# A change to a kernel

A Trainium2 kernel in raw Bass. Each change is traced through the code before it is run; then its result is given, and at the end why.

## The inputs

The reference program's inputs, by name, type and shape:

~~~text
L0_attn_hidden_states: float32 [1, 1024, 512]
L0_attn_in_proj_w: float32 [18560, 512]
L0_attn_conv_w: float32 [10240, 1, 4]
L0_attn_conv_b: float32 [10240]
L0_attn_dt_bias: float32 [128]
L0_attn_A_log: float32 [128]
L0_attn_D: float32 [128]
L0_attn_norm_w: float32 [8192]
L0_attn_out_proj_w: float32 [512, 8192]
L0_ffn_w_gate: float32 [1376, 512]
L0_ffn_w_up: float32 [1376, 512]
L0_ffn_w_down: float32 [512, 1376]
~~~

## The kernel

This version passes the check below. Parts that the changes do not touch are left out, as marked.

~~~python
from contextlib import ExitStack
import numpy as np
import concourse.bass as bass
from concourse import mybir
from concourse.alu_op_type import AluOpType as ALU
F32 = mybir.dt.float32
F32R = mybir.dt.float32r
ACT = mybir.ActivationFunctionType
TOK = 1024
DIM = 512
KT = DIM // 128
HEADS, HEAD_P, GROUPS, STATE = 128, 64, 8, 128
INTER = HEADS * HEAD_P
CHUNK = 128
NCH = TOK // CHUNK
HSTEPS = 2 * GROUPS
HH = HEADS // HSTEPS
HC = HH * HEAD_P
XT = HC // 128
SLOTS = HSTEPS * NCH
CONV_TILES = (INTER + 2 * GROUPS * STATE) // 128
DT_TILE = CONV_TILES
FF = 1376
FT = (FF + 127) // 128
FFN_TILE = DT_TILE + 1
# ... lines 26 to 34 stand in the diff
    last_d = nc.dram_tensor("last_scratch", (1, NCH * HEADS), F32, kind="Internal").ap()
    tabs_d = nc.dram_tensor("tables_scratch", (HSTEPS, 128, 4 * NCH * HH), F32, kind="Internal").ap()
    e_last_d = nc.dram_tensor("chunk_decay_scratch", (HSTEPS, 128, NCH * HH), F32, kind="Internal").ap()
    outer = ExitStack()
    with outer:
        names = (
            "x_in0 x_in1 unit_in0 unit_in1 cw_in small_in raw_in tab_in0 tab_in1 abc_in0 abc_in1 d_in acs_out last_out last_in tabs_out "
            "cw_half neg_a ident ident_ready stats eps_var rstd xn xn_t xt_h xt_l mhalf "
            "unit_h unit_l unit_ready tap0 tap tanh_u unit_done bc_copied "
# ... lines 44 to 50 stand in the diff
            return stack.enter_context(nc.sbuf_tensor(name, shape, dt))
        acc = sb(outer, "acc", [128, NCH, DIM])
        ssq = sb(outer, "ssq", [128, SLOTS])
        ident = sb(outer, "ident", [128, 128])
        mhalf = sb(outer, "mhalf", [128, NCH])
        unit_raw = sb(outer, "unit_raw", [128, KT, 128])
        unit_wh = [sb(outer, f"unit_wh{i}", [128, KT, 128], F32R) for i in range(2)]
        unit_wl = [sb(outer, f"unit_wl{i}", [128, KT, 128], F32R) for i in range(2)]
        xt_h = sb(outer, "xt_h", [128, KT, TOK], F32R)
        xt_l = sb(outer, "xt_l", [128, KT, TOK], F32R)
        bn = sb(outer, "bn", [128, NCH, 6])
        mv = sb(outer, "mv", [128, NCH, 2])
        veps = sb(outer, "veps", [128, NCH])
        rstd = sb(outer, "rstd", [128, NCH])
# ... lines 65 to 70 left out
        psum = outer.enter_context(nc.psum_tensor("psum", [128, 8, 512], F32))
        prod = psum[:, 0:2, :].rearrange("p b n -> p (b n)")
        mamba(nc, sem, sb, locals())
        ffn(nc, sb, locals())
def mamba(nc, sem, sb, o):
    acc, ssq, ident, mhalf, unit_raw, unit_wh, unit_wl = (o[k] for k in ("acc", "ssq", "ident", "mhalf", "unit_raw", "unit_wh", "unit_wl"))
    xt_h, xt_l, bn, mv, veps, rstd, psum, prod = (o[k] for k in ("xt_h", "xt_l", "bn", "mv", "veps", "rstd", "psum", "prod"))
# ... lines 78 to 89 left out
    with inner:
        def t(name, shape, dt=F32):
            return sb(inner, name, shape, dt)
        xch = [xch0, t("xch1", [128, XT, TOK])]
        bc = t("bc", [128, 2, TOK])
# ... lines 95 to 100 left out
        cw = t("cw", [128, CONV_TILES, 5])
        tabs = [t(f"tabs{i}", [128, 5, NCH, HH]) for i in range(2)]
        dskip = [t(f"dskip{i}", [128, HH]) for i in range(2)]
        abc = [t(f"abc{i}", [128, HH, CHUNK]) for i in range(2)]
        lm = [t(f"lm{i}", [128, HH, CHUNK]) for i in range(2)]
        gb = t("gb", [128, 2, 128])
        xtok = t("xtok", [128, HC])
        xdt = t("xdt", [128, HC])
        xdec = t("xdec", [128, HC])
# ... lines 110 to 112 left out
        zg = t("zg", [128, HC])
# ... lines 114 to 117 left out
        raws = [unit_raw[:, :, :], xskip[:, :].rearrange("p (k n) -> p k n", k=KT)]
        xin = acc
        soft, a_dt = lm[0][:, :, :], lm[1][:, :, :]
        p_prod3 = prod.rearrange("p (c l) -> p c l", c=NCH)
        cum = abc[0][:, :, :]
        last_bc = abc[1][:, :, :].rearrange("p h l -> p (h l)").rearrange("p (c h) -> p c h", c=NCH)
        tab_stage = xch[1][:, :, :].rearrange("p a n -> p (a n)").rearrange(
            "p (s k c h) -> p s k c h", s=HSTEPS, k=4, c=NCH)
# ... lines 126 to 137 stand in the diff
            return ap.unsqueeze(2).to_broadcast([128, HH, HEAD_P])
        def unit_no(g, half, i):
            return PRE + 10 * g + 5 * half + i
        def unit_tile(g, half, i):
            hs = 2 * g + half
            if i < XT:
                return (hs + 1) * XT + i
            return HSTEPS * XT + GROUPS * half + g + 1
        def unit_dst(half, i):
            return xch[1 - half][:, i, :] if i < XT else bc_next[:, half, :]
        def units(half, last):
            return 0 if last and half else (XT if last else XT + 1)
        PRE_TILES = [DT_TILE, 0, 1, 2, 3, HSTEPS * XT, HSTEPS * XT + GROUPS]
        PRE_DST = [None] + [xch[0][:, i, :] for i in range(XT)] + [bc[:, 0, :], bc[:, 1, :]]
# ... lines 152 to 167 left out
        def skip_added(eng, hs, m, c):
            if c == 0:
                eng.wait_ge(sem["y"], m + 1)
            else:
                eng.wait_ge(sem["y_sum"], 7 * hs + c)
        def groups(eng, group):
            group(0, True, False)
            with eng.Fori(1, GROUPS - 1) as g:
                group(g, False, False)
            group(GROUPS - 1, False, True)
# ... lines 178 to 187 stand in the diff
            def load_unit(no, tile):
                place = unit_raw_of(no)[0]
                sp.dma_start(raws[place], w_unit[tile, :, :, :]).then_inc(sem[f"unit_in{place}"], 16)
            def load_abc(par, c, h0):
                src = acs_d[c, bass.ds(h0, HH), :].rearrange("h l -> (h l)").partition_broadcast(128)
                sp.dma_start(abc[par][:, :, :].rearrange("p h l -> p (h l)"), src).then_inc(sem[f"abc_in{par}"], 16)
# ... lines 194 to 200 left out
            for i in range(2):
                half_x = slice(i * NCH // 2, (i + 1) * NCH // 2)
                sp.dma_start(xin[:, half_x, :], x.rearrange("(c p) d -> p c d", p=128)[:, half_x, :]).then_inc(sem[f"x_in{i}"], 16)
            load_unit(0, PRE_TILES[0])
            load_unit(1, PRE_TILES[1])
            sp.dma_start(hcol[:, 0:1], dt_bias.rearrange("(h a) -> h a", a=1)).then_inc(sem["small_in"], 16)
# ... lines 207 to 213 stand in the diff
            sp.dma_start(acs_d.rearrange("c h l -> h c l"), cum).then_inc(sem["acs_out"], 16)
            sp.wait_ge(sem["nacs"], 1)
            sp.dma_start(last_d, acs_t[127:128, :, :].rearrange("p c h -> p (c h)")).then_inc(sem["last_out"], 16)
# ... lines 217 to 225 stand in the diff
            sp.dma_start(tabs_d.rearrange("s p n -> p s n"),
                         xch[1][:, :, :].rearrange("p a n -> p (a n)").rearrange("p (s n) -> p s n", s=HSTEPS)
                         ).then_inc(sem["tabs_out"], 16)
            sp.wait_ge(sem["acs_out"], 16)
            sp.wait_ge(sem["dtacs_t"], 2)
            load_abc(0, 0, 0)
            sp.wait_ge(sem["e_last"], 1)
            sp.dma_start(e_last_d.rearrange("s p n -> p s n"),
                         bc_next[:, 0, :].rearrange("p (s n) -> p s n", s=HSTEPS)).then_inc(sem["tabs_out"], 16)
# ... lines 235 to 245 left out
                            sp.dma_start(x1, x.rearrange("(c p) d -> p c d", p=128)).then_inc(sem["f_x"], 16)
# ... lines 247 to 270 left out
        def _(pool):
            pool.memset(ident[:, :], 0.0).then_inc(sem["ident"], 1)
            pool.memset(mhalf[:, :], -0.5).then_inc(sem["mhalf"], 1)
            pool.wait_ge(sem["ident"], 1)
# ... lines 275 to 278 left out
            def unit_low(no, buf, prelude):
                pool.wait_ge(sem["unit_h"], no + 1)
                if prelude is None or prelude >= 2:
                    pool.wait_ge(sem["unit_ready"], no - 1)
                low(unit_wl[buf][:, :, :], raws[unit_raw_of(no)[0]], unit_wh[buf][:, :, :], "unit_l")
# ... lines 284 to 287 left out
                pool.sem_inc(sem["waited"], 1)
# ... lines 289 to 299 left out
            def finish_pool(c):
                for k, ready, done, src, dst in ((c - 2, "f_veps", "f_rstd", veps, rstd), (c - 3, "f_veps1", "f_rstd1", veps2, rstd2)):
                    if 0 <= k < NCH:
                        pool.wait_ge(sem[ready], k + 1)
                        pool.tensor_tensor(dst[:, k:k + 1], src[:, k:k + 1], mhalf[:, k:k + 1], ALU.pow).then_inc(sem[done], 1)
            def mask(n, c, filled):
                pool.wait_ge(sem[f"abc_in{c % 2}"], 16 * filled)
                carry_wait()
                a = abc[c % 2][:, :, :]
# ... lines 309 to 311 left out
            for i in range(2):
                hx = slice(i * NCH // 2, (i + 1) * NCH // 2)
                pool.wait_ge(sem["eps_var"], i + 1)
                pool.tensor_tensor(rstd[:, hx], veps[:, hx], mhalf[:, hx], ALU.pow).then_inc(sem["rstd"], 1)
# ... lines 316 to 325 stand in the diff
            mask(0, 0, 1)
            def group(g, first, last):
                for half in range(2):
                    for c in range(NCH):
# ... lines 330 to 333 left out
                        if last and half == 1:
# ... lines 335 to 342 left out
                                               ALU.mult).then_inc(sem["xdec"], 1)
# ... lines 344 to 346 left out
                                           per_head(tb[:, 3, c, :]), ALU.mult).then_inc(sem["xdt"], 1)
# ... lines 348 to 372 left out
            pool.wait_ge(sem["waited"], SLOTS + HSTEPS)
        @block.scalar
        def _(act):
            def unit_high(no, buf, early):
                place, filled = unit_raw_of(no)
                act.wait_ge(sem[f"unit_in{place}"], 16 * filled)
# ... lines 379 to 390 stand in the diff
                act.wait_ge(sem["raw_in"], 16 * (2 * hs + 1))
                act.activation(gate_wh[par][:, k, :], raw[:, k * HC:(k + 1) * HC], ACT.Copy).then_inc(sem["gate_h"], 1)
            def out_high(hs):
                for i in range(XT):
                    act.wait_ge(sem["out_scaled"], XT * hs + i + 1)
                    act.activation(out_wh[:, i, :], raw[:, i * DIM:(i + 1) * DIM], ACT.Copy).then_inc(sem["out_h"], 1)
            def decays(n, c, half, g):
# ... lines 398 to 400 left out
                for h in range(HH):
                    last = act.activation(lm[c % 2][:, h, :], abc[c % 2][:, h, :], ACT.Exp, bias=tabs[half][:, 0, c, h:h + 1])
# ... lines 403 to 409 left out
                act.wait_ge(sem["ztr"], m + 1)
                act.activation(zt_h[:, :, :].rearrange("p a n -> p (a n)"), p_tr, ACT.Copy).then_inc(sem["zh"], 1)
            def finish_act(c):
                k = c - 4
                if 0 <= k < NCH:
                    act.wait_ge(sem["f_xnt"], k + 1)
                    act.activation(xt_h[:, :, k * CHUNK:(k + 1) * CHUNK],
                                   psum[:, k % 2, :].rearrange("p (k n) -> p k n", k=KT), ACT.Copy).then_inc(sem["f_xth"], 1)
            def square(m):
                act.wait_ge(sem["z"], m + 1)
                act.activation(y[:, :], y[:, :], ACT.Square, accum_out=ssq[:, bass.ds(m, 1)]).then_inc(sem["ysq"], 1)
            unit_high(0, 0, True)
            unit_high(1, 1, True)
# ... lines 423 to 429 stand in the diff
                gate_high(0, 0, k)
            act.wait_ge(sem["unit_ready"], 1)
            act.activation(soft, p_prod3, ACT.Identity, bias=hcol[:, 0:1]).then_inc(sem["dt_lin"], 1)
            act.wait_ge(sem["dt_lin"], 1)
            act.activation(a_dt, soft, ACT.Abs).then_inc(sem["dt_abs"], 1)
# ... lines 435 to 456 stand in the diff
            decays(0, 0, 0, 0)
            def group(g, first, last):
                for half in range(2):
                    for c in range(NCH):
# ... lines 461 to 463 left out
                        more = not (last and half)
                        unit = UNIT_SLOTS.index(c) if c in UNIT_SLOTS and UNIT_SLOTS.index(c) < units(half, last) else None
# ... lines 466 to 474 left out
                        if unit is not None:
                            no = unit_no(g, half, unit)
# ... lines 477 to 484 left out
                        if not start:
                            if not (first and half == 0 and c == 1):
                                act.wait_ge(sem["outp"], n - 1)
                            z_high(n - 1)
                        act.wait_ge(sem["gate_ready"], n + 1)
                        if not start:
                            act.wait_ge(sem["ztr"], n)
                        act.activation(zg[:, :], p_gate, ACT.Tanh, scale=0.5).then_inc(sem["gate_tanh"], 1)
# ... lines 493 to 499 stand in the diff
                                act.wait_ge(sem["ydiag"], n)
                            decays(n + 1, (c + 1) % NCH, h2 % 2, g2)
                        if c == 0 and not start:
                            act.wait_ge(sem["outp"], n)
                            out_high(hs)
                        if last and half == 1:
# ... lines 506 to 512 left out
            act.wait_ge(sem["outp"], SLOTS - 1)
# ... lines 514 to 517 left out
        def _(dve):
            def taps(k, w, dst, which, prod=prod):
                for j in which:
                    dve.wait_ge(sem["tap0"], k + 1) if j == 1 else dve.wait_ge(sem["tap"], 3 * k + j - 1)
                    dve.scalar_tensor_tensor(dst[:, j:TOK], prod[:, 0:TOK - j], w[:, 3 - j:4 - j], dst[:, j:TOK],
                                             ALU.mult, ALU.add).then_inc(sem["tap"], 1)
            def silu(k, dst):
                dve.wait_ge(sem["tanh_u"], k + 1)
                dve.scalar_tensor_tensor(dst, th_u[:, :], 1.0, dst, ALU.add, ALU.mult).then_inc(sem["unit_done"], 1)
# ... lines 527 to 531 left out
                        dve.wait_ge(sem["ysq"], m)
                    dve.tensor_tensor(y[:, :], p_ydiag, xskip[:, :], ALU.add).then_inc(sem["y"], 1)
                else:
                    dve.wait_ge(sem["y_sum"], 7 * hs + c)
# ... lines 536 to 540 left out
                dve.wait_ge(sem["zh"], m + 1)
                dve.tensor_tensor(zt_l[:, :, :].rearrange("p a n -> p (a n)"), p_tr,
                                  zt_h[:, :, :].rearrange("p a n -> p (a n)").bitcast(F32), ALU.subtract).then_inc(sem["zl"], 1)
            def add_out(m, c, first_hs):
                dve.wait_ge(sem["outp"], m + 1)
                if first_hs:
                    dve.tensor_copy(acc[:, c, :], p_out).then_inc(sem["acc"], 1)
                else:
                    dve.tensor_tensor(acc[:, c, :], acc[:, c, :], p_out, ALU.add).then_inc(sem["acc"], 1)
            def finish_dve(c):
                k = c - 4
                if 0 <= k < NCH:
                    dve.wait_ge(sem["f_xth"], k + 1)
                    sl = slice(k * CHUNK, (k + 1) * CHUNK)
                    dve.tensor_tensor(xt_l[:, :, sl], psum[:, k % 2, :].rearrange("p (k n) -> p k n", k=KT),
                                      xt_h[:, :, sl].bitcast(F32), ALU.subtract).then_inc(sem["f_xtl"], 1)
                k = c - 3
                if 0 <= k < NCH:
                    dve.wait_ge(sem["f_rstd1"], k + 1)
                    if k >= 2:
                        dve.wait_ge(sem["f_xnt"], k - 1)
                    dve.tensor_scalar(bc_next[:, k % 2, 0:DIM], x1[:, k, :], mv2[:, k, 0:1], rstd2[:, k:k + 1],
                                      ALU.subtract, ALU.mult).then_inc(sem["f_xn"], 1)
                k = c - 2
                if 0 <= k < NCH:
                    dve.wait_ge(sem["f_rstd"], k + 1)
                    dve.tensor_scalar(acc[:, k, :], acc[:, k, :], mv[:, k, 0:1], rstd[:, k:k + 1],
                                      ALU.subtract, ALU.mult).then_inc(sem["f_mix"], 1)
                    dve.wait_ge(sem["f_mix"], k + 1)
                    if k == 0:
                        dve.wait_ge(sem["f_x"], 16)
                    dve.tensor_tensor(x1[:, k, :], x1[:, k, :], acc[:, k, :], ALU.add).then_inc(sem["f_x1"], 1)
                    dve.wait_ge(sem["f_x1"], k + 1)
                    dve.bn_stats(bn[:, k, :], x1[:, k, :]).then_inc(sem["f_stats1"], 1)
                    dve.wait_ge(sem["f_stats1"], 2 * k + 1)
                    dve.bn_aggr(mv2[:, k, :], bn[:, k, :]).then_inc(sem["f_stats1"], 1)
                    dve.wait_ge(sem["f_stats1"], 2 * k + 2)
                    dve.tensor_scalar(veps2[:, k:k + 1], mv2[:, k, 1:2], LN_EPS, None, ALU.add).then_inc(sem["f_veps1"], 1)
                k = c - 1
                if 0 <= k < NCH:
                    dve.wait_ge(sem["ysq"], SLOTS - NCH + k + 1)
                    dve.tensor_reduce(ss[:, k:k + 1], ssq[:, :].rearrange("p (s c) -> p c s", c=NCH)[:, k, :],
                                      mybir.AxisListType.X, ALU.add).then_inc(sem["f_ss"], 1)
                    dve.wait_ge(sem["acc"], SLOTS - NCH + k + 1)
                    dve.bn_stats(bn[:, k, :], acc[:, k, :]).then_inc(sem["f_stats"], 1)
                    dve.wait_ge(sem["f_ss"], 2 * k + 1)
                    dve.tensor_scalar(ss[:, k:k + 1], ss[:, k:k + 1], LN_EPS / INTER, LN_EPS * RMS_EPS,
                                      ALU.mult, ALU.add).then_inc(sem["f_ss"], 1)
                    dve.wait_ge(sem["f_stats"], 2 * k + 1)
                    dve.bn_aggr(mv[:, k, :], bn[:, k, :]).then_inc(sem["f_stats"], 1)
                    dve.wait_ge(sem["f_stats"], 2 * k + 2)
                    dve.wait_ge(sem["f_ss"], 2 * k + 2)
                    dve.tensor_tensor(veps[:, k:k + 1], mv[:, k, 1:2], ss[:, k:k + 1], ALU.add).then_inc(sem["f_veps"], 1)
            for i in range(2):
                cs = range(i * NCH // 2, (i + 1) * NCH // 2)
                dve.wait_ge(sem[f"x_in{i}"], 16)
                for c in cs:
                    dve.bn_stats(bn[:, c, :], xin[:, c, :]).then_inc(sem["stats"], 1)
                for c in cs:
                    dve.wait_ge(sem["stats"], c + 1 + i * NCH // 2)
                    dve.bn_aggr(mv[:, c, :], bn[:, c, :]).then_inc(sem["stats"], 1)
# ... lines 602 to 637 stand in the diff
                              ALU.mult, ALU.mult).then_inc(sem["dt_a"], 1)
            dve.memset(xdt[:, 0:CHUNK], 1.0).then_inc(sem["dt_a"], 1)
            dve.wait_ge(sem["dt_a"], 2)
# ... lines 641 to 667 stand in the diff
                        n = 16 * g + 8 * half + c
                        hs = 2 * g + half
                        start = first and half == 0 and c == 0
                        unit = UNIT_SLOTS.index(c) if c in UNIT_SLOTS and UNIT_SLOTS.index(c) < units(half, last) else None
                        dve.wait_ge(sem["lmat"], n + 1)
                        dve.wait_ge(sem["gb"], n + 1)
                        dve.tensor_tensor(lm[c % 2][:, :, :], lm[c % 2][:, :, :],
                                          gb[:, 0, :].unsqueeze(1).to_broadcast([128, HH, CHUNK]), ALU.mult
                                          ).then_inc(sem["mmat"], 1)
# ... lines 677 to 683 stand in the diff
                            z_low(n - 1)
# ... lines 685 to 700 stand in the diff
                            dve.tensor_tensor(heads(y[:, :]), heads(p_yoff), per_head(tabs[half][:, 1, c, :]),
                                              ALU.mult).then_inc(sem["yoff_e"], 1)
# ... lines 703 to 715 left out
                        if c > 0:
                            dve.wait_ge(sem["xskip"], n + 1)
                            dve.wait_ge(sem["yoff_e"], 7 * hs + c)
                            dve.tensor_tensor(y[:, :], y[:, :], xskip[:, :], ALU.add).then_inc(sem["y_sum"], 1)
                        if 0 < c < NCH - 1:
                            dve.wait_ge(sem["states"], k + 1)
                            dve.wait_ge(sem["s_dec"], 6 * hs + c)
# ... lines 723 to 729 stand in the diff
                            finish_dve(c)
            groups(dve, group)
            dve.wait_ge(sem["outp"], SLOTS - 1)
# ... lines 733 to 736 left out
            dve.wait_ge(sem["ysq"], SLOTS)
            dve.wait_ge(sem["acc"], SLOTS)
        @block.tensor
        def _(pe):
            def product(dst, pairs):
                n = 3 * len(pairs)
                i = 0
                for (lh, ll), (rh, rl) in pairs:
                    for a, b in ((lh, rh), (ll, rh), (lh, rl)):
                        mm = pe.matmul(dst, a, b, start=(i == 0), stop=(i == n - 1))
                        i += 1
                return mm
# ... lines 749 to 757 stand in the diff
                    mm = product(dst[:, sl], [((unit_wh[buf][:, k, :], unit_wl[buf][:, k, :]),
                                                (xt_h[:, k, sl], xt_l[:, k, sl])) for k in range(KT)])
                mm.then_inc(sem["unit_ready"], 1)
            def to_tokens(n, c, par, copies):
                sl = slice(c * CHUNK, (c + 1) * CHUNK)
                for i in range(XT):
                    mm = pe.transpose(p_tr[:, i * 128:(i + 1) * 128], xch[par][:, i, sl], ident[:, :])
                mm.then_inc(sem["xtr"], 1)
# ... lines 766 to 769 left out
            def z_transpose(m):
                pe.wait_ge(sem["z"], m + 1)
                for i in range(XT):
                    mm = pe.transpose(p_tr[:, i * 128:(i + 1) * 128], zg[:, i * 128:(i + 1) * 128], ident[:, :])
                mm.then_inc(sem["ztr"], 1)
            def project_out(m):
                pe.wait_ge(sem["zl"], m + 1)
                product(p_out, [((zt_h[:, i, :], zt_l[:, i, :]), (out_wh[:, i, :], out_wl[:, i, :]))
                                for i in range(XT)]).then_inc(sem["outp"], 1)
            def finish_pe(c):
                k = c - 4
                if 0 <= k < NCH:
                    pe.wait_ge(sem["f_xn"], k + 1)
                    if k >= 2:
                        pe.wait_ge(sem["f_xtl"], k - 1)
                    for i in range(KT):
                        mm = pe.transpose(psum[:, k % 2, i * 128:(i + 1) * 128], bc_next[:, k % 2, i * 128:(i + 1) * 128], ident[:, :])
                    mm.then_inc(sem["f_xnt"], 1)
# ... lines 788 to 803 stand in the diff
            mm.then_inc(sem["dtacs_t"], 1)
# ... lines 805 to 813 stand in the diff
                for half in range(2):
                    for c in range(NCH):
# ... lines 816 to 818 left out
                        more = not (last and half)
                        u = UNIT_SLOTS.index(c) if c in UNIT_SLOTS and UNIT_SLOTS.index(c) < units(half, last) else None
                        sl = slice(c * CHUNK, (c + 1) * CHUNK)
                        def gate():
                            if c == 0:
                                pe.wait_ge(sem["gate_l"], KT * (hs + 1))
# ... lines 825 to 842 left out
                        if c < NCH - 1:
                            k = 7 * hs + c
                            pe.wait_ge(sem["xdec"], k + 1)
                            if not start:
                                pe.wait_ge(sem["s_new"], k)
                            pe.matmul(p_state, gb[:, 1, :], xdec[:, :], start=True, stop=True).then_inc(sem["states"], 1)
                        pe.wait_ge(sem["mmat"], n + 1)
                        pe.wait_ge(sem["xdt"], n + 1)
                        if not start:
                            pe.wait_ge(sem["y"], n)
                        for h in range(HH):
                            hc = slice(h * HEAD_P, (h + 1) * HEAD_P)
                            mm = pe.matmul(p_ydiag[:, hc], lm[c % 2][:, h, :], xdt[:, hc], start=True, stop=True)
# ... lines 856 to 862 stand in the diff
                            to_tokens(n + 1, (c + 1) % NCH, (half + (c + 1) // NCH) % 2,
                                      g + 1 if half == 1 and c == NCH - 1 else None)
                        if last and half == 1:
                            finish_pe(c)
                        if not start:
                            if c == 1:
                                pe.wait_ge(sem["out_l"], XT * (hs + 1))
                            if not (first and half == 0 and c == 1):
                                pe.wait_ge(sem["acc"], n - 1)
                            project_out(n - 1)
            groups(pe, group)
            pe.wait_ge(sem["acc"], SLOTS - 1)
# ... lines 875 to 878 left out
def ffn(nc, sb, o):
    acc, ssq, ident, mhalf, unit_raw, unit_wh, unit_wl = (o[k] for k in ("acc", "ssq", "ident", "mhalf", "unit_raw", "unit_wh", "unit_wl"))
    xt_h, xt_l, bn, mv, veps, rstd, psum = (o[k] for k in ("xt_h", "xt_l", "bn", "mv", "veps", "rstd", "psum"))
    w_unit, w_down, out, x1, main = (o[k] for k in ("w_unit", "w_down", "out", "x1", "sem"))
    NEXT = PRE + 10 * (GROUPS - 1) + XT
    inner = ExitStack()
    with inner:
# ... lines 886 to 891 left out
        sem = {n: inner.enter_context(nc.semaphore(n)) for n in names}
# ... lines 893 to 912 left out
        def _(sp):
            for u in range(UN):
                no = NEXT + u
# ... lines 916 to 928 left out
        def _(pool):
            for j in range(FT):
                if j:
                    for u in (2 * j, 2 * j + 1):
                        no = NEXT + u
# ... lines 934 to 943 left out
        def _(act):
            def unit_high(no):
                u = no - NEXT
                act.wait_ge(sem[f"f_in{u % 2}"], 16 * (u // 2))
                act.wait_ge(main["unit_ready"], no - 1)
                act.activation(unit_wh[no % 2][:, :, :], f_raw[u % 2][:, :, :], ACT.Copy).then_inc(main["unit_h"], 1)
# ... lines 950 to 1027 left out
        def _(pe):
            def down(c, js):
                for j in js:
                    a = q[:, j, c * CHUNK:(c + 1) * CHUNK]
                    pe.matmul(psum[:, (c + 4) % 8, :], a, down_h[:, j, :], start=(j == 0), stop=False)
                    mm = pe.matmul(psum[:, (c + 4) % 8, :], a, down_l[:, j, :], start=False, stop=(j == FT - 1))
                return mm
            for j in range(FT):
                for u, dst in ((0, p_gate(j)), (1, p_up(j))):
                    no = NEXT + 2 * j + u
# ... lines 1038 to 1040 left out
                    for b in range(2):
                        sl = slice(512 * b, 512 * b + 512)
                        for k in range(KT):
# ... lines 1044 to 1046 left out
                            mm = pe.matmul(dst[:, sl], wh, xl, start=False, stop=(k == KT - 1))
# ... lines 1048 to 1086 left out
~~~

## The check

Each version is built for the chip and then run in the instruction-level simulator with its race detector on. The run must end, and the outputs must be finite and agree with the reference within bounds. A version can fail by a data race, a semaphore race, a deadlock, NaN or inf, wrong values, a read of memory that it has not written, or a refusal by the build. The simulator fills memory that was never written with NaN and refuses most reads of bytes that still belong to an earlier tile.

## Change 1, to the kernel above

~~~diff
--- before.py
+++ after.py
@@ -26,9 +26,11 @@
 LN_EPS = 1e-5
 RMS_EPS = 1e-5
 BIG = -1.0e30
-LOG1P_ODD = (17, 15, 13, 11, 9, 7, 5, 3)
+LOG1P = (0.81093022, -0.288527112, 0.132609004, -0.0676876083, 0.0366354813,
+         -0.0205715984, 0.0115760967, -0.00674296332, 0.0052534578, -0.00325637847)
 ROUND = float(2 ** 23)
 PRE = 7
+POOL_UNITS = 2
 UNIT_SLOTS = [0, 1, 3, 4, 6]
 def build(nc, x, w_unit, w_gate, w_out, conv_wb, dt_bias, a_log, d_skip, w_down, out):
     acs_d = nc.dram_tensor("acs_scratch", (NCH, HEADS, CHUNK), F32, kind="Internal").ap()
@@ -44,7 +46,7 @@
             "dt_lin dt_abs dt_exp dt_step dt_soft dt_a scan dtacs_t nacs e_tab decay_in decay dtdec e_last "
             "gate_h gate_l gate_ready gate_tanh gate_silu gate_used out_scaled out_h out_l "
             "xtr xtok bg gb masked lmat mmat xdec xdt xskip yoff states ydiag s_dec s_new yoff_e "
-            "waited f_x f_ss f_stats f_veps f_rstd f_mix f_x1 f_stats1 f_veps1 f_rstd1 f_xn f_xnt f_xth f_xtl y_sum y ysq z ztr zh zl outp acc"
+            "p_tap0 p_tap p_tanh p_done waited f_x f_ss f_stats f_veps f_rstd f_mix f_x1 f_stats1 f_veps1 f_rstd1 f_xn f_xnt f_xth f_xtl y_sum y ysq z ztr zh zl outp acc"
         ).split()
         sem = {n: outer.enter_context(nc.semaphore(n)) for n in names}
         def sb(stack, name, shape, dt=F32):
@@ -126,12 +128,20 @@
         by_step = "p c (s h) -> p s c h"
         e_stage = bc_next[:, 0, :].rearrange("p (s c h) -> p s c h", s=HSTEPS, c=NCH)
         dts = bc_next[:, 1, :].rearrange("p (c h) -> p c h", c=NCH)
-        acs_t = bc[:, 0, :].rearrange("p (c h) -> p c h", c=NCH)
+        acs_t = lm[1][:, :, :].rearrange("p h l -> p (h l)").rearrange("p (c h) -> p c h", c=NCH)
         p_dt = psum[:, 2:4, :].rearrange("p b n -> p (b n)").rearrange("p (c h) -> p c h", c=NCH)
         p_acs = psum[:, 4:6, :].rearrange("p b n -> p (b n)").rearrange("p (c h) -> p c h", c=NCH)
         prod_b = psum[:, 6:8, :].rearrange("p b n -> p (b n)")
         def pre_prod(u):
             return prod if u % 2 == 0 else prod_b
+        tap_terms = [[xch[1][:, i, :] for i in range(3)], [bc[:, 0, :], bc[:, 1, :], xch[1][:, 3, :]]]
+        COPIED = POOL_UNITS + 1
+        prod_copy = acc[:, 0:2, :].rearrange("p b n -> p (b n)")
+        pool_th = acc[:, 2:4, :].rearrange("p b n -> p (b n)")
+        def conv_in(u):
+            return prod_copy if u == COPIED else pre_prod(u)
+        def conv_no(no):
+            return no - 1 - POOL_UNITS
         def heads(ap):
             return ap.rearrange("p (h c) -> p h c", h=HH)
         def per_head(ap):
@@ -178,10 +188,9 @@
         def xt_low(dve, c):
             dve.wait_ge(sem["xt_h"], c + 1)
             sl = slice(c * CHUNK, (c + 1) * CHUNK)
-            dve.tensor_tensor(xt_l[:, :, sl], psum[:, 2 + c % 2, :].rearrange("p (k n) -> p k n", k=KT),
+            dve.tensor_tensor(xt_l[:, :, sl], psum[:, 2 + c % 4, :].rearrange("p (k n) -> p k n", k=KT),
                               xt_h[:, :, sl].bitcast(F32), ALU.subtract).then_inc(sem["xt_l"], 1)
-        def norm_ap(c, k):
-            return (y, zg)[c % 2][:, k * 128:(k + 1) * 128]
+        norm_buf = [y, zg, xdt, xdec]
         block = inner.enter_context(nc.Block())
         @block.sync
         def _(sp):
@@ -207,7 +216,7 @@
             sp.dma_start(hcol[:, 1:2], a_log.rearrange("(h a) -> h a", a=1)).then_inc(sem["small_in"], 16)
             sp.dma_start(cw[:, :, :], conv_wb).then_inc(sem["cw_in"], 16)
             sp.dma_start(raw[:, 0:KT * HC], w_gate[0, :, :]).then_inc(sem["raw_in"], 16)
-            for u in range(2, 5):
+            for u in range(2, PRE):
                 sp.wait_ge(sem["unit_l"], u - 1)
                 load_unit(u, PRE_TILES[u])
             sp.wait_ge(sem["scan"], NCH)
@@ -217,9 +226,9 @@
             sp.wait_ge(sem["last_out"], 16)
             sp.dma_start(abc[1][:, :, :].rearrange("p h l -> p (h l)"),
                          last_d[0, :].partition_broadcast(128)).then_inc(sem["last_in"], 16)
-            for u in range(5, PRE + 2):
+            for u in range(PRE, PRE + 2):
                 sp.wait_ge(sem["unit_l"], u - 1)
-                load_unit(u, PRE_TILES[u] if u < PRE else unit_tile(0, 0, u - PRE))
+                load_unit(u, unit_tile(0, 0, u - PRE))
             sp.wait_ge(sem["gate_l"], KT)
             sp.dma_start(raw[:, :], w_out[0, :, :]).then_inc(sem["raw_in"], 16)
             sp.wait_ge(sem["dtdec"], 1)
@@ -316,10 +325,21 @@
             unit_low(0, 0, 0)
             unit_low(1, 1, 1)
             unit_low(2, 0, 2)
+            unit_low(3, 1, 3)
+            for u in range(1, 1 + POOL_UNITS):
+                dst = PRE_DST[u]
+                for j in (1, 2, 3):
+                    pool.wait_ge(sem["p_tap0"], 4 * u)
+                    if j > 1:
+                        pool.wait_ge(sem["p_tap"], 3 * (u - 1) + j - 1)
+                    pool.tensor_tensor(dst[:, j:TOK], dst[:, j:TOK], tap_terms[u - 1][j - 1][:, 0:TOK - j],
+                                       ALU.add).then_inc(sem["p_tap"], 1)
+                unit_low(u + 3, (u + 3) % 2, u + 3)
+                pool.wait_ge(sem["p_tanh"], 2 * u)
+                pool.tensor_tensor(dst, pool_th, dst, ALU.mult).then_inc(sem["p_done"], 1)
+            unit_low(6, 0, 6)
             for k in range(KT):
                 gate_low(0, 0, k)
-            for u in range(3, PRE):
-                unit_low(u, u % 2, u)
             out_scale(0)
             out_low(0)
             unit_low(PRE, PRE % 2, None)
@@ -379,12 +399,12 @@
                 if not early:
                     act.wait_ge(sem["unit_ready"], no - 1)
                 act.activation(unit_wh[buf][:, :, :], raws[place], ACT.Copy).then_inc(sem["unit_h"], 1)
-            def tap0(no, w, dst, prod=prod):
+            def tap0(no, w, dst, prod=prod, done="tap0"):
                 act.wait_ge(sem["unit_ready"], no + 1)
-                act.activation(dst, prod, ACT.Identity, bias=w[:, 4:5], scale=w[:, 3:4]).then_inc(sem["tap0"], 1)
+                act.activation(dst, prod, ACT.Identity, bias=w[:, 4:5], scale=w[:, 3:4]).then_inc(sem[done], 1)
             def tanh_unit(k, dst):
                 act.wait_ge(sem["tap"], 3 * (k + 1))
-                if not isinstance(k, int) or k:
+                if not (isinstance(k, int) and k == 0):
                     act.wait_ge(sem["unit_done"], k)
                 act.activation(th_u[:, :], dst, ACT.Tanh).then_inc(sem["tanh_u"], 1)
             def gate_high(hs, par, k):
@@ -423,7 +443,7 @@
             for c in range(NCH):
                 act.wait_ge(sem["xn_t"], c + 1)
                 act.activation(xt_h[:, :, c * CHUNK:(c + 1) * CHUNK],
-                               psum[:, 2 + c % 2, :].rearrange("p (k n) -> p k n", k=KT), ACT.Copy).then_inc(sem["xt_h"], 1)
+                               psum[:, 2 + c % 4, :].rearrange("p (k n) -> p k n", k=KT), ACT.Copy).then_inc(sem["xt_h"], 1)
             act.wait_ge(sem["small_in"], 32)
             act.activation(hcol[:, 2:3], hcol[:, 1:2], ACT.Exp).then_inc(sem["neg_a"], 1)
             for k in range(KT):
@@ -435,22 +455,46 @@
             act.wait_ge(sem["dt_abs"], 1)
             act.activation(a_dt, a_dt, ACT.Exp, scale=-1.0).then_inc(sem["dt_exp"], 1)
             unit_high(2, 0, False)
-            for u in range(1, PRE):
+            unit_high(3, 1, False)
+            def pre_tap0(u):
                 act.wait_ge(sem["cw_half"], 1)
-                if u == PRE - 2:
-                    act.wait_ge(sem["dtdec"], 1)
-                tap0(u, cw[:, PRE_TILES[u], :], PRE_DST[u], pre_prod(u))
-                if u + 2 <= PRE:
-                    k = u + 2
-                    unit_high(k, k % 2, False)
-                tanh_unit(u - 1, PRE_DST[u])
-                if u == 1:
-                    act.wait_ge(sem["nacs"], 1)
-                    act.activation(tab_stage[:, :, 1, :, :], acs_t.rearrange(by_step, s=HSTEPS), ACT.Exp).then_inc(sem["e_tab"], 1)
-                if u == 2:
-                    act.wait_ge(sem["decay_in"], 1)
-                    act.activation(acs_t, acs_t, ACT.Exp).then_inc(sem["decay"], 1)
-                    act.activation(e_stage, last_bc.rearrange(by_step, s=HSTEPS), ACT.Exp).then_inc(sem["e_last"], 1)
+                w = cw[:, PRE_TILES[u], :]
+                if u <= POOL_UNITS:
+                    act.wait_ge(sem["unit_ready"], u + 1)
+                    for j in (1, 2, 3):
+                        act.activation(tap_terms[u - 1][j - 1], pre_prod(u), ACT.Copy, scale=w[:, 3 - j:4 - j]).then_inc(sem["p_tap0"], 1)
+                if u == COPIED:
+                    act.wait_ge(sem["unit_ready"], u + 1)
+                    act.activation(prod_copy, pre_prod(u), ACT.Copy)
+                tap0(u, w, PRE_DST[u], pre_prod(u), "p_tap0" if u <= POOL_UNITS else "tap0")
+            def pool_tanh(u):
+                act.wait_ge(sem["p_tap"], 3 * u)
+                if u > 1:
+                    act.wait_ge(sem["p_done"], u - 1)
+                act.activation(pool_th, PRE_DST[u], ACT.Tanh).then_inc(sem["p_tanh"], 1)
+                act.wait_ge(sem["p_tanh"], 2 * u - 1)
+                act.activation(pool_th, pool_th, ACT.Copy, bias=1.0).then_inc(sem["p_tanh"], 1)
+            pre_tap0(1)
+            unit_high(4, 0, False)
+            pre_tap0(2)
+            pool_tanh(1)
+            unit_high(5, 1, False)
+            pre_tap0(3)
+            unit_high(6, 0, False)
+            pre_tap0(4)
+            pool_tanh(2)
+            tanh_unit(conv_no(3), PRE_DST[3])
+            act.wait_ge(sem["nacs"], 1)
+            act.activation(tab_stage[:, :, 1, :, :], acs_t.rearrange(by_step, s=HSTEPS), ACT.Exp).then_inc(sem["e_tab"], 1)
+            pre_tap0(5)
+            tanh_unit(conv_no(4), PRE_DST[4])
+            act.wait_ge(sem["decay_in"], 1)
+            act.activation(acs_t, acs_t, ACT.Exp).then_inc(sem["decay"], 1)
+            act.activation(e_stage, last_bc.rearrange(by_step, s=HSTEPS), ACT.Exp).then_inc(sem["e_last"], 1)
+            tanh_unit(conv_no(5), PRE_DST[5])
+            unit_high(PRE, PRE % 2, False)
+            pre_tap0(6)
+            tanh_unit(conv_no(6), PRE_DST[6])
             out_high(0)
             tok_copies(0)
             act.wait_ge(sem["dtacs_t"], 2)
@@ -493,7 +537,7 @@
                         if 2 <= c < 2 + KT and more:
                             gate_high(hs + 1, 1 - half, c - 2)
                         if unit is not None:
-                            tanh_unit(no - 1, unit_dst(half, unit))
+                            tanh_unit(conv_no(no), unit_dst(half, unit))
                         if c < NCH - 1 or more:
                             g2, h2 = norm_half(g, half + (c + 1) // NCH)
                             if not start:
@@ -602,36 +646,32 @@
                 dve.wait_ge(sem["stats"], NCH * (i + 1))
                 dve.tensor_scalar(veps[:, cs.start:cs.stop], mv[:, cs.start:cs.stop, 1], LN_EPS, None, ALU.add
                                   ).then_inc(sem["eps_var"], 1)
-            norm_buf = [y, zg]
             for c in range(NCH):
                 if c % (NCH // 2) == 0:
                     dve.wait_ge(sem["rstd"], 1 + 2 * c // NCH)
+                if c >= 4:
+                    dve.wait_ge(sem["xn_t"], c - 3)
+                dve.tensor_scalar(norm_buf[c % 4][:, :], xin[:, c, :], mv[:, c, 0:1], rstd[:, c:c + 1],
+                                  ALU.subtract, ALU.mult).then_inc(sem["xn"], 1)
                 if c >= 2:
-                    dve.wait_ge(sem["xn_t"], c - 1)
-                dve.tensor_scalar(norm_buf[c % 2][:, :], xin[:, c, :], mv[:, c, 0:1], rstd[:, c:c + 1],
-                                  ALU.subtract, ALU.mult).then_inc(sem["xn"], 1)
-                if c >= 1:
-                    xt_low(dve, c - 1)
+                    xt_low(dve, c - 2)
+            xt_low(dve, NCH - 2)
             xt_low(dve, NCH - 1)
             dve.wait_ge(sem["cw_in"], 16)
             dve.tensor_scalar(cw[:, :, :], cw[:, :, :], 0.5, None, ALU.mult).then_inc(sem["cw_half"], 1)
-            power, series = abc[0][:, :, :], abc[1][:, :, :]
+            u_half, series = abc[0][:, :, :], abc[1][:, :, :]
             def step(i):
                 i.then_inc(sem["dt_step"], 1)
                 steps[0] += 1
                 dve.wait_ge(sem["dt_step"], steps[0])
             steps = [0]
             dve.wait_ge(sem["dt_exp"], 1)
-            step(dve.tensor_scalar(power, a_dt, 2.0, None, ALU.add))
-            step(dve.reciprocal(power, power))
-            step(dve.tensor_tensor(a_dt, a_dt, power, ALU.mult))
-            step(dve.tensor_tensor(power, a_dt, a_dt, ALU.mult))
-            step(dve.tensor_scalar(series, power, 1.0 / LOG1P_ODD[0], None, ALU.mult))
-            for odd in LOG1P_ODD[1:]:
-                step(dve.scalar_tensor_tensor(series, series, 1.0 / odd, power, ALU.add, ALU.mult))
-            step(dve.scalar_tensor_tensor(series, series, 1.0, a_dt, ALU.add, ALU.mult))
-            step(dve.tensor_scalar(soft, soft, 0.0, None, ALU.max))
-            dve.scalar_tensor_tensor(soft, series, 2.0, soft, ALU.mult, ALU.add).then_inc(sem["dt_soft"], 1)
+            step(dve.tensor_scalar(u_half, a_dt, 0.5, None, ALU.subtract))
+            step(dve.tensor_scalar(series, u_half, LOG1P[-1], None, ALU.mult))
+            for coefficient in LOG1P[-2:0:-1]:
+                step(dve.scalar_tensor_tensor(series, series, coefficient, u_half, ALU.add, ALU.mult))
+            step(dve.scalar_tensor_tensor(series, series, LOG1P[0], a_dt, ALU.add, ALU.mult))
+            dve.scalar_tensor_tensor(soft, soft, 0.0, series, ALU.max, ALU.add).then_inc(sem["dt_soft"], 1)
             dve.wait_ge(sem["neg_a"], 1)
             dve.wait_ge(sem["dt_soft"], 1)
             dve.tensor_scalar(a_dt.rearrange("p h l -> p (h l)"), soft.rearrange("p h l -> p (h l)"), hcol[:, 2:3], -1.0,
@@ -641,27 +681,34 @@
             for c in range(NCH):
                 dve.tensor_tensor_scan(cum[:, c, :], xdt[:, 0:CHUNK], a_dt[:, c, :], 0.0,
                                        ALU.mult, ALU.add).then_inc(sem["scan"], 1)
-            for u in range(1, PRE):
-                if u == 1:
-                    dve.wait_ge(sem["cw_half"], 1)
-                taps(u - 1, cw[:, PRE_TILES[u], :], PRE_DST[u], (1, 2, 3), pre_prod(u))
-                silu(u - 1, PRE_DST[u])
-                if u == 1:
-                    dve.wait_ge(sem["dtacs_t"], 2)
-                    dve.tensor_copy(acs_t, p_acs).then_inc(sem["nacs"], 1)
-                    dve.tensor_copy(dts, p_dt).then_inc(sem["nacs"], 1)
-                    dve.wait_ge(sem["nacs"], 2)
-                    dve.tensor_copy(tab_stage[:, :, 3, :, :], dts.rearrange(by_step, s=HSTEPS))
-                    dve.tensor_scalar(tab_stage[:, :, 0, :, :], acs_t.rearrange(by_step, s=HSTEPS), -1.0, None, ALU.mult
-                                      ).then_inc(sem["nacs"], 1)
-                    dve.wait_ge(sem["nacs"], 3)
-                    dve.wait_ge(sem["last_in"], 16)
-                    dve.wait_ge(sem["e_tab"], 1)
-                    dve.tensor_tensor(acs_t, last_bc, acs_t, ALU.subtract).then_inc(sem["decay_in"], 1)
-                if u == 2:
-                    dve.wait_ge(sem["decay"], 1)
-                    dve.tensor_tensor(tab_stage[:, :, 2, :, :], acs_t.rearrange(by_step, s=HSTEPS),
-                                      dts.rearrange(by_step, s=HSTEPS), ALU.mult).then_inc(sem["dtdec"], 1)
+            def pre_taps(u):
+                taps(conv_no(u), cw[:, PRE_TILES[u], :], PRE_DST[u], (1, 2, 3), conv_in(u))
+            def pre_silu(u):
+                silu(conv_no(u), PRE_DST[u])
+            dve.wait_ge(sem["cw_half"], 1)
+            pre_taps(3)
+            dve.wait_ge(sem["dtacs_t"], 2)
+            dve.tensor_copy(acs_t, p_acs).then_inc(sem["nacs"], 1)
+            dve.tensor_copy(dts, p_dt).then_inc(sem["nacs"], 1)
+            pre_silu(3)
+            dve.wait_ge(sem["nacs"], 2)
+            dve.wait_ge(sem["p_tap"], 3 * POOL_UNITS)
+            dve.tensor_copy(tab_stage[:, :, 3, :, :], dts.rearrange(by_step, s=HSTEPS))
+            dve.tensor_scalar(tab_stage[:, :, 0, :, :], acs_t.rearrange(by_step, s=HSTEPS), -1.0, None, ALU.mult
+                              ).then_inc(sem["nacs"], 1)
+            pre_taps(4)
+            dve.wait_ge(sem["nacs"], 3)
+            dve.wait_ge(sem["last_in"], 16)
+            dve.wait_ge(sem["e_tab"], 1)
+            dve.tensor_tensor(acs_t, last_bc, acs_t, ALU.subtract).then_inc(sem["decay_in"], 1)
+            pre_silu(4)
+            pre_taps(5)
+            dve.wait_ge(sem["decay"], 1)
+            dve.tensor_tensor(tab_stage[:, :, 2, :, :], acs_t.rearrange(by_step, s=HSTEPS),
+                              dts.rearrange(by_step, s=HSTEPS), ALU.mult).then_inc(sem["dtdec"], 1)
+            pre_silu(5)
+            pre_taps(6)
+            pre_silu(6)
             def group(g, first, last):
                 for half in range(2):
                     for c in range(NCH):
@@ -677,7 +724,7 @@
                         if unit is not None:
                             no = unit_no(g, half, unit)
                             w, dst = cw[:, unit_tile(g, half, unit), :], unit_dst(half, unit)
-                            taps(no - 1, w, dst, (1,))
+                            taps(conv_no(no), w, dst, (1,))
                         if not start:
                             if not (first and half == 0 and c == 1):
                                 dve.wait_ge(sem["outp"], n - 1)
@@ -685,16 +732,16 @@
                         if c == 7 and half == 1 and not last:
                             dve.wait_ge(sem["bg"], n + 1)
                             dve.wait_ge(sem["yoff"], 7 * hs + 7)
-                            dve.wait_ge(sem["unit_done"], unit_no(g, 1, XT))
+                            dve.wait_ge(sem["unit_done"], conv_no(unit_no(g, 1, XT)) + 1)
                             dve.tensor_copy(bc[:, :, :].rearrange("p a n -> p (a n)"),
                                             bc_next[:, :, :].rearrange("p a n -> p (a n)")).then_inc(sem["bc_copied"], 1)
                         if unit is not None:
-                            taps(no - 1, w, dst, (2,))
+                            taps(conv_no(no), w, dst, (2,))
                         dve.wait_ge(sem["gate_tanh"], n + 1)
                         dve.scalar_tensor_tensor(zg[:, :], zg[:, :], 1.0, p_gate, ALU.add, ALU.mult
                                                  ).then_inc(sem["gate_silu"], 1)
                         if unit is not None:
-                            taps(no - 1, w, dst, (3,))
+                            taps(conv_no(no), w, dst, (3,))
                         if c > 0:
                             dve.wait_ge(sem["yoff"], 7 * hs + c)
                             dve.wait_ge(sem["ysq"], n)
@@ -723,7 +770,7 @@
                             dve.tensor_tensor(state[:, :], state[:, :], p_state, ALU.add).then_inc(sem["s_new"], 1)
                         finish_y(n, c, hs, start)
                         if unit is not None:
-                            silu(no - 1, dst)
+                            silu(conv_no(no), dst)
                         if not start:
                             add_out(n - 1, (c - 1) % NCH, first and n <= NCH)
                         if last and half == 1:
@@ -749,9 +796,13 @@
             def unit(no, buf, prelude):
                 pe.wait_ge(sem["unit_l"], no + 1)
                 if prelude is None:
-                    pe.wait_ge(sem["tap"], 3 * (no - 1))
+                    pe.wait_ge(sem["tap"], 3 * conv_no(no))
+                elif prelude >= 6:
+                    pe.wait_ge(sem["tap"], 3 * conv_no(no - 2) + 3)
+                elif prelude >= 3 + POOL_UNITS:
+                    pe.wait_ge(sem["tap0"], conv_no(no - 2) + 1)
                 elif prelude >= 3:
-                    pe.wait_ge(sem["tap"], 3 * (no - 2))
+                    pe.wait_ge(sem["p_tap0"], 4 * (no - 2))
                 dst = prod if prelude is None else pre_prod(prelude)
                 for b in range(2):
                     sl = slice(512 * b, 512 * b + 512)
@@ -788,16 +839,19 @@
             pe.wait_ge(sem["ident_ready"], 1)
             for c in range(NCH):
                 pe.wait_ge(sem["xn"], c + 1)
-                if c >= 2:
-                    pe.wait_ge(sem["xt_l"], c - 1)
+                if c >= 4:
+                    pe.wait_ge(sem["xt_l"], c - 3)
                 for k in range(KT):
-                    mm = pe.transpose(psum[:, 2 + c % 2, k * 128:(k + 1) * 128], norm_ap(c, k), ident[:, :])
+                    ks = slice(k * 128, (k + 1) * 128)
+                    mm = pe.transpose(psum[:, 2 + c % 4, ks], norm_buf[c % 4][:, ks], ident[:, :])
                 mm.then_inc(sem["xn_t"], 1)
             pe.wait_ge(sem["xt_l"], NCH)
             unit(0, 0, 0)
             unit(1, 1, 1)
             pe.wait_ge(sem["dt_lin"], 1)
             unit(2, 0, 2)
+            unit(3, 1, 3)
+            unit(4, 0, 4)
             pe.wait_ge(sem["scan"], NCH)
             for c in range(NCH):
                 mm = pe.transpose(p_dt[:, c, :], soft[:, c, :], ident[:, :])
@@ -805,9 +859,10 @@
             for c in range(NCH):
                 mm = pe.transpose(p_acs[:, c, :], cum[:, c, :], ident[:, :])
             mm.then_inc(sem["dtacs_t"], 1)
-            for u in range(3, PRE):
+            for u in range(5, PRE):
                 unit(u, u % 2, u)
-            pe.wait_ge(sem["unit_done"], PRE - 1)
+            pe.wait_ge(sem["unit_done"], PRE - 1 - POOL_UNITS)
+            pe.wait_ge(sem["p_done"], POOL_UNITS)
             pe.wait_ge(sem["nacs"], 2)
             to_tokens(0, 0, 0, None)
             def group(g, first, last):
@@ -856,7 +911,7 @@
                         mm.then_inc(sem["ydiag"], 1)
                         if c < NCH - 1 or more:
                             if c == NCH - 1:
-                                pe.wait_ge(sem["unit_done"], unit_no(g, half, units(half, last)) - 1)
+                                pe.wait_ge(sem["unit_done"], conv_no(unit_no(g, half, units(half, last))))
                             if not start:
                                 pe.wait_ge(sem["zl"], n)
                             pe.wait_ge(sem["gate_silu"], n + 1)
~~~

### Trace

1. Hunks in order.
 - Constants: `LOG1P` (10 terms), `POOL_UNITS = 2`; four semaphores `p_tap0 p_tap p_tanh p_done`.
 - `acs_t` moves from `bc[:, 0]` to `lm[1]`. New views: `tap_terms` (xch[1] rows 0-3, bc rows 0-1), `prod_copy` (acc 0:2), `pool_th` (acc 2:4).
 - Normalisation: four buffers (y, zg, xdt, xdec), PSUM banks 2-5.
 - SP: loads 2..6 now precede the scan wait.
 - Pool: units 1 and 2 add taps and finish SiLU; `gate_low` comes later.
 - ACT: the prelude is unrolled; `tap0` has a selectable semaphore.
 - DVE: new log1p series, prelude for units 3..6, `conv_no` counts.
 - PE: new waits in `unit`, units 3 and 4 before the scan wait, changed `unit_done` counts.

2. Do four normalisation buffers stay ordered? DVE at c=4 waits xn_t>=1 and rewrites y, whose transpose (c=0) is done; at c=7 it waits xn_t>=4 (c=3, xdec). PE at c=4 waits xt_l>=1 before rewriting bank 2, at c=7 xt_l>=4. DVE has run `xt_low(0)` and `xt_low(1)` before c=4, so nothing cycles. The two trailing calls cover c=6 and 7. Each buffer is 512 wide, which equals DIM. The later `dve.memset(xdt...)` follows xt_low(7), hence xn_t 8.

3. Is the series right? At a=0.5, ln(1.5)/0.5 = 0.81093 and the slope is (0.33333-0.405465)/0.25 = -0.28854; both match. `LOG1P[-2:0:-1]` covers indices 8..1, then index 0 is added and the sum multiplied by a_dt. At a=1 the terms sum to 0.693147, which is ln 2. The last instruction is max(soft,0)+series, the softplus. Every earlier result is waited on through `step`.

4. Pool taps. ACT in `pre_tap0(1)` writes three scaled copies and tap0, all on p_tap0, giving 4; `pre_tap0(2)` gives 8. Pool waits 4*u, so its inputs and dst are written. For j>1 it waits p_tap>=3(u-1)+j-1: 1,2 and then 4,5. Shifting `tap_terms` by j gives w[3-j]*prod[t-j], the same arithmetic as `taps`. All Pool operands are SBUF, so the ban on PSUM for GpSimd in the Trainium skill's PSUM page is kept.

5. The SiLU of those units: `pool_tanh(1)` waits p_tap>=3, increments p_tanh to 1, waits 1, adds 1.0 in place (2). Pool waits 2 and multiplies. `pool_tanh(2)` waits p_done>=1 before rewriting pool_th, then gives 3 and 4. No overlap is left. Is an activation Copy with immediate bias, or with a `[128,1]` scale, legal? The ScalarE page gives scale and bias as immediate or pointer; it names no restriction that these forms break, though for Copy the Trainium skill does not say exactly.

6. Are acc's bytes free? `prod_copy` is written after unit_ready>=4, and PE unit 0 waits `xt_l` NCH, which follows DVE's last read of xin. `pool_th` is written later on ACT. The main loop's first write of acc is on DVE after outp; PE got there through unit_done>=4 and p_done>=2, so both temporaries are dead.

7. `act.activation(prod_copy, ...)` carries no increment; can DVE read early? The next ACT instruction increments tap0, which DVE awaits. ACT's queue is strict FIFO per the TensorE page; `decays` likewise runs over h keeping only the last instruction. Completion of the later activation is the evidence here. FIFO start alone is weaker, but in-order retirement on one ACT pipe holds the read, so only a small doubt remains.

8. Reuse of xch[1] and bc. ACT writes tab_stage slot 1 after `pool_tanh(2)`, which waited p_tap>=6. DVE writes slots 3 and 0 after its own `wait_ge(sem["p_tap"], 3 * POOL_UNITS)`, which is 6. `pre_tap0(5)` and `pre_tap0(6)` write bc rows after the same ACT wait. Hence every scaled term has been read before it is overwritten.

9. acs_t on lm[1], which is also a_dt. The last reader of a_dt is the scan on DVE; the copy waits dtacs_t>=2, and PE waited scan 8 before that. Readers: last_d DMA after nacs 1, ACT e_tab after nacs 1, DVE's `tensor_scalar` into tab_stage slot 0 after nacs 2. The subtract waits nacs 3, last_in (after last_out) and e_tab. The in-place Exp waits decay_in; dtdec waits decay. The removed ACT wait on dtdec guarded bc[:, 0], no longer acs_t. The next writer of lm[1] is decays(1) on ACT, after tanh_unit(conv_no(6)) waited tap>=12, which DVE issues after dtdec. That orders it.

10. PSUM reuse. Unit 3 rewrites prod_b after p_tap0>=4 (all four ACT reads of unit 1). Unit 4 rewrites prod after p_tap0>=8. Unit 5 rewrites prod_b after tap0>=conv_no(3)+1=1; unit 3's product has by then been copied, and DVE reads the copy through `conv_in`. Unit 6 waits tap>=3*1+3=6, so DVE has finished unit 4. Unit 7 waits tap>=3*4=12. Banks 2-5 receive p_dt and p_acs after xt_l NCH.

11. Deadlock, by following the queues.
 - ACT unit_high(2),(3) need unit_ready 1,2. Pool unit_low(3) follows, PE unit 3 needs p_tap0 4 from `pre_tap0(1)`, which needs only unit_ready 2 and cw_half.
 - unit_high(4) needs unit_ready 3; unit_low(4) follows u=1's taps; PE unit 4 needs unit_l 5 and p_tap0 8, both available.
 - SP's load 6 needs unit_l 5, so cum's DMA does not depend on itself.
 - unit_high(6) needs unit_ready 5 (unit 4), before `pool_tanh(2)`; Pool waits for p_tanh 4 after unit_low(5), whose unit_h 6 and unit_ready 4 are met earlier.
 - DVE: pre_taps(3), dtacs_t (PE after unit 4 and scan), then tanh_u 1, reached by ACT without DVE. DVE's pre_taps(4) needs tap0 2, already issued.
 - ACT's pre_tap0(5) needs unit 5: unit_l 6 from Pool, tap0 1. decay_in needs SP's last_in, needing nacs 1, given early.
 - unit_high(7) needs load 7: unit_l 6 and unit_ready 6. pre_tap0(6) needs unit 6: tap 6, unit_l 7.
 - Pool's late gate_low still precedes out_scale, and SP's w_out load waits gate_l after load 8 (unit_l 7). No cycle appears.

12. Main-loop counts. The first main unit has no=7, conv 4: tap0>=5, tap 13.., unit_done>=4 before its tanh; the prelude gave 4 of each. The bc copy: the old bound was `no` when k=no-1; the new is conv+1=no-2, lower by exactly two. PE's end-of-half bound: the old unit_no-1 becomes conv_no=unit_no-3, again lower by two. The left-out main-loop lines cannot be checked for stale counts.

13. Weighing. No printed line gives a cycle, an unordered pair or a wrong number. The riskiest new access is DVE's read of `prod_copy`, closed by the wait on tap0 following it on ACT; next is reuse of xch[1] as tab_stage, closed by `dve.wait_ge(sem["p_tap"], 3 * POOL_UNITS)`. Residual doubt lies in Copy's operand forms and in unseen lines. The forecast is that it passes.

Verdict before the run: it passes the check (chance of passing: 85 in 100).

### Result

The version passed the check.

## Why change 1 passed

A near version was refused by the build:

~~~text
ValueError: I-552: Engine Pool is invalid for TensorScalarPtr instruction. Must be DVE. A scalar_tensor_tensor runs only on the Vector engine (DVE), and the compiler refuses the program. Use nc.vector.scalar_tensor_tensor
  line 1131, in kernel: build(nc, *aps, out)
  line 75, in build: mamba(nc, sem, sb, locals())
  line 277, in mamba: @block.gpsimd
  line 334, in _: pool.scalar_tensor_tensor(dst[:, j:TOK], conv_in(u)[:, 0:TOK - j], w[:, 3 - j:4 - j], dst[:, j:TOK],
~~~

From that version to this one:

~~~diff
--- before.py
+++ after.py
@@ -135,8 +135,10 @@
         def pre_prod(u):
             return prod if u % 2 == 0 else prod_b
-        prod_copy = [acc[:, 2 * u:2 * u + 2, :].rearrange("p b n -> p (b n)") for u in range(3)]
-        pool_th = acc[:, 6:8, :].rearrange("p b n -> p (b n)")
+        tap_terms = [[xch[1][:, i, :] for i in range(3)], [bc[:, 0, :], bc[:, 1, :], xch[1][:, 3, :]]]
+        COPIED = POOL_UNITS + 1
+        prod_copy = acc[:, 0:2, :].rearrange("p b n -> p (b n)")
+        pool_th = acc[:, 2:4, :].rearrange("p b n -> p (b n)")
         def conv_in(u):
-            return prod_copy[u - 1] if u <= 3 else pre_prod(u)
+            return prod_copy if u == COPIED else pre_prod(u)
         def conv_no(no):
             return no - 1 - POOL_UNITS
@@ -215,5 +217,5 @@
             sp.dma_start(cw[:, :, :], conv_wb).then_inc(sem["cw_in"], 16)
             sp.dma_start(raw[:, 0:KT * HC], w_gate[0, :, :]).then_inc(sem["raw_in"], 16)
-            for u in range(2, 5):
+            for u in range(2, PRE):
                 sp.wait_ge(sem["unit_l"], u - 1)
                 load_unit(u, PRE_TILES[u])
@@ -225,7 +227,7 @@
             sp.dma_start(abc[1][:, :, :].rearrange("p h l -> p (h l)"),
                          last_d[0, :].partition_broadcast(128)).then_inc(sem["last_in"], 16)
-            for u in range(5, PRE + 2):
+            for u in range(PRE, PRE + 2):
                 sp.wait_ge(sem["unit_l"], u - 1)
-                load_unit(u, PRE_TILES[u] if u < PRE else unit_tile(0, 0, u - PRE))
+                load_unit(u, unit_tile(0, 0, u - PRE))
             sp.wait_ge(sem["gate_l"], KT)
             sp.dma_start(raw[:, :], w_out[0, :, :]).then_inc(sem["raw_in"], 16)
@@ -326,15 +328,14 @@
             unit_low(3, 1, 3)
             for u in range(1, 1 + POOL_UNITS):
-                w, dst = cw[:, PRE_TILES[u], :], PRE_DST[u]
+                dst = PRE_DST[u]
                 for j in (1, 2, 3):
-                    if j == 1:
-                        pool.wait_ge(sem["p_tap0"], u)
-                    else:
+                    pool.wait_ge(sem["p_tap0"], 4 * u)
+                    if j > 1:
                         pool.wait_ge(sem["p_tap"], 3 * (u - 1) + j - 1)
-                    pool.scalar_tensor_tensor(dst[:, j:TOK], conv_in(u)[:, 0:TOK - j], w[:, 3 - j:4 - j], dst[:, j:TOK],
-                                              ALU.mult, ALU.add).then_inc(sem["p_tap"], 1)
+                    pool.tensor_tensor(dst[:, j:TOK], dst[:, j:TOK], tap_terms[u - 1][j - 1][:, 0:TOK - j],
+                                       ALU.add).then_inc(sem["p_tap"], 1)
                 unit_low(u + 3, (u + 3) % 2, u + 3)
-                pool.wait_ge(sem["p_tanh"], u)
-                pool.scalar_tensor_tensor(dst, pool_th, 1.0, dst, ALU.add, ALU.mult).then_inc(sem["p_done"], 1)
+                pool.wait_ge(sem["p_tanh"], 2 * u)
+                pool.tensor_tensor(dst, pool_th, dst, ALU.mult).then_inc(sem["p_done"], 1)
             unit_low(6, 0, 6)
             for k in range(KT):
@@ -458,8 +459,13 @@
             def pre_tap0(u):
                 act.wait_ge(sem["cw_half"], 1)
-                act.wait_ge(sem["unit_ready"], u + 1)
-                if u <= 3:
-                    act.activation(prod_copy[u - 1], pre_prod(u), ACT.Copy)
-                tap0(u, cw[:, PRE_TILES[u], :], PRE_DST[u], pre_prod(u), "p_tap0" if u <= POOL_UNITS else "tap0")
+                w = cw[:, PRE_TILES[u], :]
+                if u <= POOL_UNITS:
+                    act.wait_ge(sem["unit_ready"], u + 1)
+                    for j in (1, 2, 3):
+                        act.activation(tap_terms[u - 1][j - 1], pre_prod(u), ACT.Copy, scale=w[:, 3 - j:4 - j]).then_inc(sem["p_tap0"], 1)
+                if u == COPIED:
+                    act.wait_ge(sem["unit_ready"], u + 1)
+                    act.activation(prod_copy, pre_prod(u), ACT.Copy)
+                tap0(u, w, PRE_DST[u], pre_prod(u), "p_tap0" if u <= POOL_UNITS else "tap0")
             def pool_tanh(u):
                 act.wait_ge(sem["p_tap"], 3 * u)
@@ -467,4 +473,6 @@
                     act.wait_ge(sem["p_done"], u - 1)
                 act.activation(pool_th, PRE_DST[u], ACT.Tanh).then_inc(sem["p_tanh"], 1)
+                act.wait_ge(sem["p_tanh"], 2 * u - 1)
+                act.activation(pool_th, pool_th, ACT.Copy, bias=1.0).then_inc(sem["p_tanh"], 1)
             pre_tap0(1)
             unit_high(4, 0, False)
@@ -639,5 +647,4 @@
                 dve.tensor_scalar(veps[:, cs.start:cs.stop], mv[:, cs.start:cs.stop, 1], LN_EPS, None, ALU.add
                                   ).then_inc(sem["eps_var"], 1)
-            norm_buf = [y, zg]
             for c in range(NCH):
                 if c % (NCH // 2) == 0:
@@ -686,4 +693,5 @@
             pre_silu(3)
             dve.wait_ge(sem["nacs"], 2)
+            dve.wait_ge(sem["p_tap"], 3 * POOL_UNITS)
             dve.tensor_copy(tab_stage[:, :, 3, :, :], dts.rearrange(by_step, s=HSTEPS))
             dve.tensor_scalar(tab_stage[:, :, 0, :, :], acs_t.rearrange(by_step, s=HSTEPS), -1.0, None, ALU.mult
@@ -795,5 +803,5 @@
                     pe.wait_ge(sem["tap0"], conv_no(no - 2) + 1)
                 elif prelude >= 3:
-                    pe.wait_ge(sem["p_tap0"], no - 2)
+                    pe.wait_ge(sem["p_tap0"], 4 * (no - 2))
                 dst = prod if prelude is None else pre_prod(prelude)
                 for b in range(2):
~~~

The passing version holds most narrowly on what the Pool engine may execute. The near version gave Pool the taps as `pool.scalar_tensor_tensor(dst[:, j:TOK], conv_in(u)[:, 0:TOK - j], ...)`. The build refused it with "Engine Pool is invalid for TensorScalarPtr instruction. Must be DVE". That rule comes from the message.

The passing lines split each fused operation. ACT makes the scaled terms with `ACT.Copy, scale=w[:, 3 - j:4 - j]`, and Pool only adds them: `pool.tensor_tensor(dst[:, j:TOK], dst[:, j:TOK], tap_terms[u - 1][j - 1][:, 0:TOK - j],`. The 1.0 is added by `ACT.Copy, bias=1.0`, so Pool only multiplies.

The split needs its own order. Pool waits `4 * u` on `p_tap0` (4, then 8), PE waits `4 * (no - 2)` before refilling the bank, Pool waits `2 * u` on `p_tanh`, and DVE waits `3 * POOL_UNITS` = 6 before `tab_stage` overwrites the terms in `xch[1]`.

By reading, not run, the near version has two more faults behind the refusal. Its leftover `norm_buf = [y, zg]` has no entry for `c % 4` = 2. Its load of unit 5 sits behind `nacs`, which needs `pre_taps(3)`, which needs `pre_tap0(3)`, issued after `unit_high(5)`. The load range up to `PRE` removes that cycle.

The trace in hindsight. The forecast was right. Step 4 comes nearest to the decisive point: it follows the Pool `tensor_tensor` taps and their counts of 4 and 8. It tests the operands only for PSUM and does not ask which instructions Pool accepts, the rule on which the near version broke. Step 8 closes the reuse of the terms, and step 11 the load order.

Step 11 is false in "reached by ACT without DVE": `tanh_unit(conv_no(3), ...)` waits `tap` >= 3, which DVE's `pre_taps(3)` supplies. That comes earlier on DVE, so there is still no cycle.

Step 6 is false in "`pool_th` is written later on ACT": `pool_tanh(1)` stands before `pre_tap0(3)`, which writes `prod_copy`. Its conclusion stands, because `pre_tap0(1)` has by then waited `unit_ready` >= 2, and PE's unit 0 follows `xt_l` NCH. In step 12, "4 of each" fits `tap0` and `unit_done`; `tap` stands at 12 after the prelude.

The pass settles, for this build and simulator, step 5's doubt on the Copy forms. Step 7 rested on in-order retirement, a guess that the pass does not settle for the chip. Step 12 left unseen main-loop lines open.

To carry over. When work moves from the Vector engine to Pool, check each instruction form, not only its operands' memory: `scalar_tensor_tensor` is refused on Pool. Where it is split into several instructions, recount every wait on the semaphores that they now increment.
